# A change to a kernel

A Trainium2 kernel in raw Bass. Each change is traced through the code before it is run; then its result is given, and at the end why.

## The inputs

From the reference program:

~~~python
kernel_name = 'mk_perceiver_d2_seqx_r2_0c2e60'
~~~

The reference program's inputs, by name, type and shape:

~~~text
x: float32 [4, 128, 512]
ctx_1024: float32 [4, 2048, 512]
L0_xattn_Wq: float32 [512, 512]
L0_xattn_bq: float32 [512]
L0_xattn_Wk: float32 [512, 512]
L0_xattn_bk: float32 [512]
L0_xattn_Wv: float32 [512, 512]
L0_xattn_bv: float32 [512]
L0_xattn_Wo: float32 [512, 512]
L0_xattn_bo: float32 [512]
L0_attn_W_in: float32 [2320, 512]
L0_attn_conv_w: float32 [1280, 4]
L0_attn_conv_b: float32 [1280]
L0_attn_dt_bias: float32 [16]
L0_attn_A_log: float32 [16]
L0_attn_D_param: float32 [16]
L0_attn_norm_w: float32 [1024]
L0_attn_W_out: float32 [512, 1024]
L0_ffn_gate_w: float32 [8, 512]
L0_ffn_gate_b: float32 [8]
L0_ffn_expert_bias: float32 [8]
L0_ffn_w1: float32 [8, 512, 2048]
L0_ffn_b1: float32 [8, 2048]
L0_ffn_w2: float32 [8, 2048, 512]
L0_ffn_b2: float32 [8, 512]
L1_xattn_w_q: float32 [512, 512]
L1_xattn_b_q: float32 [512]
L1_xattn_w_kv: float32 [512, 1024]
L1_xattn_b_kv: float32 [1024]
L1_xattn_w_out: float32 [512, 512]
L1_xattn_b_out: float32 [512]
L1_attn_Wq: float32 [512, 512]
L1_attn_bq: float32 [512]
L1_attn_Wk: float32 [512, 512]
L1_attn_bk: float32 [512]
L1_attn_Wv: float32 [512, 512]
L1_attn_bv: float32 [512]
L1_attn_Wo: float32 [512, 512]
L1_attn_bo: float32 [512]
L1_ffn_gate_w: float32 [8, 512]
L1_ffn_w_gate: float32 [8, 256, 512]
L1_ffn_w_up: float32 [8, 256, 512]
L1_ffn_w_down: float32 [8, 512, 256]
~~~

## The kernel

This version passes the check below. Parts that the changes do not touch are left out, as marked.

~~~python
from contextlib import ExitStack
import math
import concourse.bass as bass
from concourse import mybir
F32 = mybir.dt.float32
ALU = mybir.AluOpType
ACT = mybir.ActivationFunctionType
AX = mybir.AxisListType
P = 128
B = 4
T = B * P
D = 512
KD = D // P
# ... lines 14 to 17 left out
H = 16
DK = D // H
G = H // 4
DI = 1024
NS = 128
HD = 64
CB = (DI + 2 * NS) // P
TAPS = 4
# ... lines 26 to 31 stand in the diff
IB = I1 // P
MASK = 1.0e12
EPS = 1e-5
COL = {}
# ... lines 36 to 44 left out
for _name, _w in (("bo0", D), ("bv1", D), ("bo1", D), ("bv2", D), ("bo2", D),
# ... lines 46 to 50 left out
class Tiles:
    def __init__(self, sems, plan, banks=8):
        self.ready, self.read = sems[0], {"act": sems[1], "dve": sems[2]}
# ... lines 54 to 56 left out
        for n, (key, reader) in enumerate(plan):
# ... lines 58 to 62 left out
    def bank(self, key):
        return self.number[key] % self.banks
    def wait_free(self, pe, key):
        n = self.number[key] - self.banks
        if n >= 0:
            old = self.keys[n]
            pe.wait_ge(self.read[self.reader[old]], self.count[old])
    def wait_ready(self, eng, key):
        eng.wait_ge(self.ready, self.number[key] + 1)
    def wait_read(self, eng, key):
        eng.wait_ge(self.read[self.reader[key]], self.count[key])
    def signal(self, key):
        return self.read[self.reader[key]]
def build(nc, a, out):
    ctx = ExitStack()
    with ctx:
        def sb(name, shape):
            return ctx.enter_context(nc.sbuf_tensor(name, shape, F32))
        def sem(name):
            return ctx.enter_context(nc.semaphore(name))
# ... lines 83 to 87 left out
        X = sb("X", [P, B, D])
        xn = sb("xn", [P, B, D])
        cols = sb("cols", [P, NCOL])
        bv0 = sb("bv0", [P, D])
        heads_of = sb("heads_of", [P, 4])
        ident = sb("ident", [P, P])
        ones8 = sb("ones8", [E, P])
        ramp8 = sb("ramp8", [P, E])
        stats = sb("stats", [P, B, 6])
        mv = sb("mv", [P, B, 2])
        small = sb("small", [P, 8, B])
        gat = sb("gat", [P, 6, B * E])
        topv = sb("topv", [P, 4, B])
        onehot = sb("onehot", [P, B, E])
        choice = sb("choice", [P, B, E])
        csum_blk = sb("csum_blk", [P, B * NZB, KD])
        csum = sb("csum", [P, KD, B])
        negmax = sb("negmax", [P, 2, 4])
# ... lines 106 to 111 stand in the diff
        sb("fence", [P, (OVERLAY + 32) // 4])
        ctx_raw = overlay("ctx_raw", 36 * KB, [P, NZB, KD, ZB])
        ctx_hi = overlay("ctx_hi", 4 * KB, [P, NZB, KD, ZB], F32R)
        ctx_lo = overlay("ctx_lo", 36 * KB, [P, NZB, KD, ZB], F32R)
        KT_hi = [overlay(f"KT_hi{n}", (68 + 16 * n) * KB, [P, Z], F32R) for n in range(2)]
        KT_lo = [overlay(f"KT_lo{n}", (76 + 16 * n) * KB, [P, Z], F32R) for n in range(2)]
        w_raw = overlay("w_raw", 84 * KB, [P, 2, KD, D])
        V = [overlay(f"V{n}", (100 + 16 * n) * KB, [P, ZC, 2 * P]) for n in range(2)]
        xnT0 = overlay("xnT0", 116 * KB, [P, KD, T])
        wq0 = overlay("wq0", 124 * KB, [P, KD, D])
        probs = overlay("probs", 132 * KB, [P, Z])
        probsT = overlay("probsT", 140 * KB, [P, 4, 4, P])
        w_hi = overlay("w_hi", 148 * KB, [P, 2, KD, D], F32R)
        w_lo = overlay("w_lo", 164 * KB, [P, 2, KD, D], F32R)
# ... lines 126 to 129 left out
        xnT = overlay("xnT", 136 * KB, [P, KD, T])
# ... lines 131 to 134 left out
        causal = overlay("causal", 174 * KB, [P, 4, P])
# ... lines 136 to 145 left out
        def part(at, *shape, dt_p=P):
            n = math.prod(shape)
            assert at * 512 + n <= ARENA, (at, shape)
            v = arena[0:dt_p, at * 512:at * 512 + n]
            if len(shape) == 2:
                v = v.rearrange("p (a b) -> p a b", a=shape[0])
            if len(shape) == 3:
                v = v.rearrange("p (a b c) -> p a b c", a=shape[0], b=shape[1])
            return v
# ... lines 155 to 173 left out
        w2q = [part(at, 4, D) for at in (27, 31, 56, 60)]
# ... lines 175 to 177 left out
        put = part(40, T)
        y_tile = part(41, D)
        slot_row = part(42, T)
        slot_diag = part(43, B, P)
        b2 = part(44, D, dt_p=E)
        onehotT = part(45, T, dt_p=E)
        wqA, wkA, wvA, woA, ctx_head = (part(at, KD, D) for at in (17, 21, 48, 52, 64))
        wqB, wkB, wvB, woB = (part(4 * n, KD, D) for n in range(4))
# ... lines 186 to 192 stand in the diff
        o1 = part(64, B, D)
        wg = [part(at, KD, I1) for at in (17, 48)]
        wu = [part(at, KD, I1) for at in (19, 50)]
        wd = [part(at, IB, D) for at in (21, 52)]
        xsT = [part(25 + 4 * n, KD, T) for n in range(2)]
        sgF = [part(33 + 2 * n, IB, T) for n in range(2)]
        huF = [part(37 + 2 * n, IB, T) for n in range(2)]
        ps = ctx.enter_context(nc.psum_tensor("ps", [P, 8, 512], F32))
        def col(name, i=0):
            return cols[:, COL[name][0] + i:COL[name][0] + i + 1]
        def row(name):
            return rows[:, ROW[name][0]:ROW[name][1]]
# ... lines 205 to 209 left out
        dve_step = sem("dve_step")
# ... lines 211 to 215 left out
        s3 = [sem("s3_ready"), sem("s3_act"), sem("s3_dve")]
# ... lines 217 to 272 left out
        wD_loaded = sem("wD_loaded")
        wE_loaded = sem("wE_loaded")
        o_ready = sem("o_ready")
        sm_scaled = sem("sm_scaled")
# ... lines 277 to 283 stand in the diff
        choiceT_ready = sem("choiceT_ready")
        choice_row = sem("choice_row")
        spread = sem("spread")
        xs_ready = sem("xs_ready")
# ... lines 288 to 294 left out
        def turn_plan(st):
            return [((st, "turn", b), "act") for b in range(B)]
# ... lines 297 to 305 left out
        for n, (b, q) in enumerate(SEG):
            plan2 += [(("seg", b, q), "act")]
            if n % 4 == 3:
                plan2 += [(("y", b, 0), "dve"), (("y", b, 1), "dve")]
        plan2 += [(("gturn", b, f), "act") for b in range(B) for f in range(2)]
        plan2 += [(("mo", b), "dve") for b in range(B)]
# ... lines 312 to 333 stand in the diff
        def value_tiles(i):
            i = i % H
            return ([i], 1) if i < 8 else ([], 0) if i < 12 else ([2 * i - 24, 2 * i - 23], 0)
        PROLOGUE = NZB + ZC // 2
# ... lines 338 to 342 left out
        def _(sp):
            def wait_in_loop(semaphore, value):
                sp.wait_ge(semaphore, value)
                sp.sem_inc(sp_waited, 1)
            sp.dma_start(X[:], a["x"].rearrange("b p d -> p b d")).then_inc(x_loaded, 16)
# ... lines 348 to 360 left out
            for dst, src in ((w_xbc, "w_xbc"), (w_zdt, "w_zdt"), (w_out, "w_out")):
                sp.dma_start(dst, a[src]).then_inc(wB_loaded, 16)
# ... lines 363 to 372 left out
            sp.wait_ge(tiles2.read["dve"], tiles2.count[("mo", B - 1)])
            sp.dma_start(b2, a["b2"]).then_inc(b2_loaded, 16)
            for dst, src in ((ctx_head, "ctx_head"), (wqA, "wqA"), (wkA, "wkA"), (wvA, "wvA"), (woA, "woA")):
                sp.dma_start(dst, a[src]).then_inc(wD_loaded, 16)
# ... lines 377 to 387 left out
            for dst, src in ((wqB, "wqB"), (wkB, "wkB"), (wvB, "wvB"), (woB, "woB")):
                sp.dma_start(dst, a[src]).then_inc(wE_loaded, 16)
            sp.wait_ge(tiles3.ready, tiles3.number[("o3", B - 1)] + 1)
# ... lines 391 to 397 left out
            sp.dma_start(out.rearrange("b p d -> p b d"), X[:]).then_inc(stored, 16)
            sp.wait_ge(stored, 16)
        @block.gpsimd
        def _(pool):
# ... lines 402 to 411 left out
            for r in range(4):
                pool.wait_ge(consts_made, 5 + r)
                pool.memset(heads_of[r * DK:(r + 1) * DK, r:r + 1], 1.0).then_inc(consts_made, 1)
# ... lines 415 to 421 left out
            def split_queries(n, q):
                mask = heads_of[:].unsqueeze(2).to_broadcast([P, 4, P])
                pool.sem_inc(pool_step, 1)
                pool.tensor_tensor(q_hi[:], q, mask, ALU.mult).then_inc(q_hi_made, 1)
                pool.wait_ge(q_hi_made, n + 1)
                pool.sem_inc(pool_step, 1)
                pool.tensor_tensor(q_lo[:], q, q_hi[:].bitcast(F32), ALU.subtract).then_inc(q_rest_made, 1)
# ... lines 429 to 460 left out
            pool.iota(own[:], [[0, 8]], base=0, channel_multiplier=1, allow_small_or_imprecise_dtypes=True)\
                .then_inc(masks_made, 1)
            pool.wait_ge(tiles2.ready, tiles2.number[("o0", B - 1)] + 1)
# ... lines 464 to 466 left out
        def _(act):
            steps = [0]
            def step(ins):
                steps[0] += 1
                ins.then_inc(act_step, 1)
                act.wait_ge(act_step, steps[0])
            def rstd_start(n):
                act.wait_ge(var_ready[n], 1)
                step(act.activation(small[:, 1], small[:, 0], ACT.Ln))
# ... lines 476 to 485 stand in the diff
                act.activation(w_hi[:, n], w_raw[:, n], ACT.Copy).then_inc(w_hi_made, 1)
            turn_read(tiles1, "n0", xnT0)
            act.wait_ge(consts_loaded, 32)
            def k_rounded(tile, g, j):
                act.wait_ge(kv_tile, tile + 1)
                act.activation(KT_hi[g % 2][:, j * ZB:(j + 1) * ZB], ps[:, 7], ACT.Identity, bias=col("bk0", g))\
                   .then_inc(kv_hi, 1)
            def exps(s, i):
                act.wait_ge(max_ready, s + 1)
                act.wait_ge(turned, 4 * s + 4)
                for c in range(2):
                    act.activation(probs[:, c * 1024:(c + 1) * 1024],
                                   ps[:, 2 * c:2 * c + 2].rearrange("p a z -> p (a z)"), ACT.Exp,
                                   bias=negmax[:, i % 2, 0:1], accum_out=rsum[:, (i // 4) % 2, i % 4, c:c + 1])\
# ... lines 500 to 538 left out
            for m in range(CB):
                tiles2.wait_ready(act, ("xbc", m))
                act.activation(preb[:, m, :, TAPS - 1:], ps[:, tiles2.bank(("xbc", m))].rearrange("p (b t) -> p b t", b=B),
                               ACT.Copy).then_inc(tiles2.read["act"], 1)
            act.wait_ge(dt_in, 1)
            act.activation(dts[:, 2], dts[:, 1], ACT.Exp, scale=-1.0).then_inc(dt_step_act, 1)
            act.wait_ge(dt_in, 2)
            act.activation(dts[:, 4], dts[:, 3], ACT.Ln).then_inc(dt_step_act, 1)
            act.activation(rinv[:, 0], row("a_log"), ACT.Exp).then_inc(dt_step_act, 1)
# ... lines 548 to 559 left out
            for b in range(B):
                for f in range(2):
                    tiles2.wait_ready(act, ("xt", b, f))
                    act.activation(xtok[:, b, f * 512:(f + 1) * 512], ps[:, tiles2.bank(("xt", b, f))],
                                   ACT.Copy).then_inc(tiles2.read["act"], 1)
            for n, (b, q) in enumerate(SEG):
# ... lines 566 to 568 left out
                act.activation(decay[:, n % 4], ps[:, tiles2.bank(("seg", b, q))], ACT.Exp)\
                   .then_inc(tiles2.read["act"], 1)
# ... lines 571 to 573 left out
            act.sem_inc(sq_ready, 1)
            act.wait_ge(dt_in, 3)
            step(act.activation(small[:, 6], small[:, 5], ACT.Ln))
            act.activation(small[:, 6], small[:, 6], ACT.Exp, scale=-0.5).then_inc(sq_ready, 1)
            for b in range(B):
                for f in range(2):
                    tiles2.wait_ready(act, ("gturn", b, f))
                    act.activation(gT[:, 4 * f:4 * f + 4, b * P:(b + 1) * P],
                                   ps[:, tiles2.bank(("gturn", b, f))].rearrange("p (k t) -> p k t", k=4),
                                   ACT.Copy).then_inc(tiles2.read["act"], 1)
# ... lines 584 to 586 left out
            act.activation(onehotT, ps[0:E, tiles2.bank("oneT")], ACT.Copy).then_inc(tiles2.read["act"], 1)
            def tile_tokens(t):
                act.wait_ge(gathered, t + 1)
                act.activation(xg, ps[:, 3].rearrange("p (k s) -> p k s", k=KD), ACT.Copy).then_inc(xg_ready, 1)
            tile_tokens(0)
            with act.Fori(0, TILES) as t:
                for q in range(4):
                    act.wait_ge(h_quarter, t * 4 + q + 1)
                    act.wait_ge(quarter_done, t * 4 + q + 3)
                    for m in range(4):
                        ins = act.activation(hT[q % 2][:, m], ps[:, q % 2, m * P:(m + 1) * P], ACT.Relu,
                                             bias=w1q[q][:, KD * FQ + m:KD * FQ + m + 1])
                    ins.then_inc(h_written, 1)
                tile_tokens(t + 1)
            def small_attention(st, norm, kbias, wait_w):
                rstd_start(norm)
                turn_read(tiles3, "n" + st, xnT)
                for m in range(G):
                    tiles3.wait_ready(act, ("k" + st, m))
                    act.activation(kT[:, m], ps[:, tiles3.bank(("k" + st, m))], ACT.Identity,
                                   bias=col(kbias, m)).then_inc(tiles3.read["act"], 1)
                if st == "3":
                    tiles3.wait_ready(act, "row0")
                    for m in range(G):
# ... lines 611 to 635 stand in the diff
            rstd_start(5)
            turn_read(tiles3, "n5", xnT)
            act.wait_ge(choice_ready, 1)
            act.activation(topv[:, 1], topv[:, 0], ACT.Sigmoid).then_inc(choice_ready, 1)
            tiles3.wait_ready(act, "choiceT")
            act.activation(choiceT[:], ps[0:E, tiles3.bank("choiceT")], ACT.Copy).then_inc(tiles3.read["act"], 1)
# ... lines 642 to 648 left out
        def _(dve):
            steps = [0]
            def step(ins):
                steps[0] += 1
                ins.then_inc(dve_step, 1)
                dve.wait_ge(dve_step, steps[0])
            def last_step(ins):
                steps[0] += 1
                ins.then_inc(dve_step, 1)
# ... lines 658 to 662 left out
            def layernorm(n):
# ... lines 664 to 669 left out
                dve.tensor_scalar(small[:, 0], mv[:, :, 1], EPS, None, ALU.add).then_inc(var_ready[n], 1)
                dve.wait_ge(rstd_guess[n], 1)
                newton(small[:, 0], small[:, 1], small[:, 2])
                for b in range(B):
                    dve.tensor_scalar(xn[:, b], X[:, b], mv[:, b, 0:1], small[:, 1, b:b + 1],
                                      ALU.subtract, ALU.mult).then_inc(xn_ready[n], 1)
            def add_output(tiles, st, bias=None):
# ... lines 677 to 680 left out
                for b in range(B):
                    tiles.wait_ready(dve, (st, b))
                    ins = dve.tensor_tensor(X[:, b], ps[:, tiles.bank((st, b))], X[:, b], ALU.add)
                    ins.then_inc(tiles.read["dve"], 1)
                tiles.wait_read(dve, (st, B - 1))
# ... lines 686 to 688 left out
            for n in range(2):
                dve.wait_ge(w_hi_made, n + 1)
                dve.tensor_tensor(w_lo[:, n], w_raw[:, n], w_hi[:, n].bitcast(F32), ALU.subtract).then_inc(w_split, 1)
            dve.wait_ge(consts_loaded, 32)
            for m in range(G):
                tiles1.wait_ready(dve, ("q0", m))
                dve.tensor_scalar(xn[:, :, m * P:(m + 1) * P],
                                  ps[:, tiles1.bank(("q0", m))].rearrange("p (b t) -> p b t", b=B), col("bq0", m), QSCALE,
                                  ALU.add, ALU.mult).then_inc(tiles1.read["dve"], 1)
            tiles1.wait_read(dve, ("q0", G - 1))
            def k_rest(k, g, j):
                dve.wait_ge(kv_hi, k + 1)
                o = slice(j * ZB, (j + 1) * ZB)
                dve.scalar_tensor_tensor(KT_lo[g % 2][:, o], ps[:, 7], col("bk0", g), KT_hi[g % 2][:, o].bitcast(F32),
                                         ALU.add, ALU.subtract).then_inc(kv_read, 1)
            def v_read(tile, v, pair):
                dve.wait_ge(kv_tile, tile + 1)
                dve.tensor_tensor(V[pair][:, 2 * v:2 * v + 2], ps[:, 7].rearrange("p (c d) -> p c d", c=2),
                                  bv0[:, pair * 2 * P:(pair + 1) * 2 * P].unsqueeze(1).to_broadcast([P, 2, 2 * P]),
                                  ALU.add).then_inc(kv_read, 1)
            def context_sum(batch, n):
                j, k = n // 2, slice(n % 2 * 2, n % 2 * 2 + 2)
                dve.wait_ge(ctx_loaded[j], batch * 16 + 16)
                dst = csum_blk[:, j, k] if isinstance(batch, int) else \
                    csum_blk[:, bass.ds(batch * NZB + j, 1), k].rearrange("p o k -> p (o k)")
                dve.tensor_reduce(dst, ctx_raw[:, j, k], AX.X, ALU.add).then_inc(ctx_summed, 1)
# ... lines 715 to 726 left out
            def group_output(n, g, batch):
# ... lines 728 to 734 left out
                dst = xn[:, batch, g * P:(g + 1) * P] if isinstance(batch, int) else \
                    xn[:, bass.ds(batch, 1), g * P:(g + 1) * P].rearrange("p o t -> p (o t)")
                dve.tensor_tensor(dst.rearrange("p (h d) -> p h d", h=4),
                                  ps[:, 6, g % 2 * P:(g % 2 + 1) * P].rearrange("p (h d) -> p h d", h=4),
                                  osum[:, 2].unsqueeze(2).to_broadcast([P, 4, DK]), ALU.mult).then_inc(o_written, 1)
# ... lines 740 to 847 left out
            for b in range(B):
# ... lines 849 to 852 left out
                for f in range(2):
# ... lines 854 to 856 left out
                    ins.then_inc(tiles2.read["dve"], 1)
# ... lines 858 to 860 left out
            dve.tensor_scalar(small[:, 5], small[:, 4], 1.0 / DI, EPS, ALU.mult, ALU.add).then_inc(dt_in, 1)
# ... lines 862 to 868 left out
            def gating(tiles, st, bias):
                for b in range(B):
                    tiles.wait_ready(dve, (st, b))
                    o = slice(b * E, (b + 1) * E)
                    src = ps[:, tiles.bank((st, b)), 0:E]
# ... lines 874 to 877 left out
                    ins.then_inc(tiles.read["dve"], 1)
                tiles.wait_read(dve, (st, B - 1))
# ... lines 880 to 922 left out
            dve.scalar_tensor_tensor(rank[:, 1], rank[:, 0], float(P), R, ALU.mult, ALU.add)\
               .then_inc(tiles2.read["dve"], 1)
# ... lines 925 to 928 left out
            dve.tensor_tensor(slot_diag, ident[:].unsqueeze(1).to_broadcast([P, B, P]),
                              slot[:].unsqueeze(2).to_broadcast([P, B, P]), ALU.mult).then_inc(diag_ready, 1)
            def pick_tile():
                dve.tensor_tensor(pick, count[:].unsqueeze(1).to_broadcast([P, B, P]),
                                  slot[:].unsqueeze(2).to_broadcast([P, B, P]), ALU.is_equal).then_inc(pick_ready, 1)
# ... lines 934 to 937 left out
            dve.tensor_copy(slot_row, ps[:, tiles2.bank("slot_row")]).then_inc(tiles2.read["dve"], 1)
            tiles2.wait_read(dve, "slot_row")
            put_tile()
            with dve.Fori(0, TILES) as t:
                dve.wait_ge(gathered, t + 1)
                dve.wait_ge(pick_ready, t + 1)
                dve.tensor_scalar(slot[:], slot[:], -float(P), None, ALU.add).then_inc(tile_step, 1)
# ... lines 945 to 951 left out
                dve.tensor_scalar(own[:, 0:1], own[:, 0:1], float(P), None, ALU.add).then_inc(tile_step, 1)
                dve.wait_ge(tile_step, t * 2 + 2)
                put_tile()
            for b in range(B):
                dve.tensor_copy(X[:, b], ps[:, 4 + b]).then_inc(y_added, 1)
            dve.wait_ge(y_added, B)
            def small_attention(st, norm, qbias, vbias, obias):
                layernorm(norm)
                for m in range(G):
                    tiles3.wait_ready(dve, ("q" + st, m))
# ... lines 962 to 1025 stand in the diff
            dve.sem_inc(csum_ready, 1)
            small_attention("3", 3, "bq1", "bv1", "bo1")
            small_attention("4", 4, "bq2", "bv2", "bo2")
            layernorm(5)
            gating(tiles3, "gate1", False)
            dve.sem_inc(choice_ready, 1)
            dve.wait_ge(choice_ready, 2)
            step(dve.tensor_tensor(choice[:], gat[:, 1].rearrange("p (b e) -> p b e", b=B),
                                   topv[:, 1].unsqueeze(2).to_broadcast([P, B, E]), ALU.mult))
            dve.sem_inc(choice_ready, 1)
# ... lines 1036 to 1052 left out
            for b in range(B):
                dve.tensor_copy(X[:, b], ps[:, 4 + b]).then_inc(y_added, 1)
        @block.tensor
        def _(pe):
            def turn(tiles, st, src, wait):
                for b in range(B):
                    wait(b)
                    tiles.wait_free(pe, (st, "turn", b))
                    for k in range(KD):
                        ins = pe.transpose(ps[:, tiles.bank((st, "turn", b)), k * P:(k + 1) * P],
                                           src[:, b, k * P:(k + 1) * P], ident[:])
                    ins.then_inc(tiles.ready, 1)
            def by_channel(tiles, key, w, m, xT, width=P):
                tiles.wait_free(pe, key)
# ... lines 1067 to 1069 left out
                ins.then_inc(tiles.ready, 1)
            def by_token(tiles, key, xT, b, w, lo, hi, chunks=KD):
                tiles.wait_free(pe, key)
# ... lines 1073 to 1075 left out
                ins.then_inc(tiles.ready, 1)
            pe.sem_inc(kv_read, 1)
            pe.sem_inc(probs_ready, 2)
            pe.sem_inc(turned, 4)
            pe.sem_inc(probsT_read["act"], 1)
            pe.sem_inc(probsT_read["dve"], 1)
            pe.sem_inc(o_written, 2)
            pe.sem_inc(quarter_done, NW)
            pe.sem_inc(h_written, 4)
            pe.sem_inc(y_written, 1)
            pe.sem_inc(combined, 1)
            pe.sem_inc(expert_done, 2)
            pe.sem_inc(spread, 2)
            pe.sem_inc(hu_ready, 4)
            pe.wait_ge(consts_made, 9)
            turn(tiles1, "n0", xn, lambda b: pe.wait_ge(xn_ready[0], b + 1))
            tiles1.wait_read(pe, ("n0", "turn", B - 1))
# ... lines 1093 to 1146 left out
            def head(s, i, n, tile, before=True, scores=True, project=True, more_values=True):
                vt, pair = value_tiles(i)
                vt = vt if more_values else []
# ... lines 1150 to 1200 left out
            for b in range(B):
                for f in range(2):
                    key = ("xt", b, f)
# ... lines 1204 to 1210 left out
            for b in range(B):
                tiles2.wait_free(pe, ("gt", b))
                pe.matmul(ps[:, tiles2.bank(("gt", b)), 0:P], conv[:, CB - 2, b * P:(b + 1) * P],
                          conv[:, CB - 1, b * P:(b + 1) * P], start=True, stop=True).then_inc(tiles2.ready, 1)
            for n, (b, q) in enumerate(SEG):
                key = ("seg", b, q)
                pe.wait_ge(seg_ready, n + 1)
                tiles2.wait_free(pe, key)
# ... lines 1219 to 1221 left out
                ins.then_inc(tiles2.ready, 1)
                if n % 4 == 3:
                    pe.wait_ge(dtx_ready, b + 1)
                    for f in range(2):
# ... lines 1226 to 1232 left out
                        ins.then_inc(tiles2.ready, 1)
            for b in range(B):
                pe.wait_ge(gated_ready, B + b + 1)
                for f in range(2):
                    key = ("gturn", b, f)
                    tiles2.wait_free(pe, key)
# ... lines 1239 to 1241 left out
                    ins.then_inc(tiles2.ready, 1)
# ... lines 1243 to 1245 left out
            turn(tiles2, "n2", xn, lambda b: pe.wait_ge(xn_ready[2], b + 1))
            tiles2.wait_read(pe, ("n2", "turn", B - 1))
# ... lines 1248 to 1257 left out
            ins.then_inc(tiles2.ready, 1)
# ... lines 1259 to 1261 left out
            ins.then_inc(tiles2.ready, 1)
# ... lines 1263 to 1288 left out
            pe.matmul(ps[:, tiles2.bank("slot_row")], ones[:], slot_diag.rearrange("p b t -> p (b t)"),
                      start=True, stop=True).then_inc(tiles2.ready, 1)
# ... lines 1291 to 1312 left out
            def small_attention(st, norm, wq, wk, wv, wo, kvT):
                turn(tiles3, "n" + st, xn, lambda b: pe.wait_ge(xn_ready[norm], b + 1))
                tiles3.wait_read(pe, ("n" + st, "turn", B - 1))
                pe.wait_ge(*((wD_loaded, 5 * 16) if st == "3" else (wE_loaded, 4 * 16)))
                for m in range(G):
                    by_channel(tiles3, ("q" + st, m), wq, m, xnT)
                for m in range(G):
                    by_channel(tiles3, ("k" + st, m), wk, m, kvT)
                for b in range(B):
                    by_token(tiles3, ("v" + st, b), kvT, b, wv, 0, D)
                if st == "3":
                    pe.wait_ge(csum_ready, 1)
                    tiles3.wait_free(pe, "row0")
                    for m in range(G):
                        for k in range(KD):
                            ins = pe.matmul(ps[:, tiles3.bank("row0"), m * B:(m + 1) * B],
                                            wv[:, k, m * P:(m + 1) * P], csum[:, k], start=(k == 0), stop=(k == KD - 1))
# ... lines 1330 to 1342 stand in the diff
                            ins = pe.matmul(ps[:, tiles3.bank(key), g * P:(g + 1) * P],
# ... lines 1344 to 1372 stand in the diff
            turn(tiles3, "n5", xn, lambda b: pe.wait_ge(xn_ready[5], b + 1))
            tiles3.wait_read(pe, ("n5", "turn", B - 1))
            g1 = cols[:, COL["gate1"][0]:COL["gate1"][1]].rearrange("p (k e) -> p k e", k=KD)
            for b in range(B):
                by_token(tiles3, ("gate1", b), xnT, b, g1, 0, E)
            pe.wait_ge(choice_ready, 3)
            tiles3.wait_free(pe, "choiceT")
            for b in range(B):
                ins = pe.transpose(ps[0:E, tiles3.bank("choiceT"), b * P:(b + 1) * P], choice[:, b], ident[:])
            ins.then_inc(tiles3.ready, 1)
            tiles3.wait_read(pe, "choiceT")
            for b in range(B):
                pe.matmul(ps[:, 4 + b], ident[:], X[:, b], start=True, stop=True)
# ... lines 1386 to 1461 left out
~~~

## The check

Each version is built for the chip and then run in the instruction-level simulator with its race detector on. The run must end, and the outputs must be finite and agree with the reference within bounds. A version can fail by a data race, a semaphore race, a deadlock, NaN or inf, wrong values, a read of memory that it has not written, or a refusal by the build. The simulator fills memory that was never written with NaN and refuses most reads of bytes that still belong to an earlier tile. The race detector takes semaphore waits and drains, with what follows from them, as order. Queue order serves between TensorE's matmuls and transposes, except in the row-tile case below; on another engine it does not order a compute instruction's write after an earlier compute instruction's read, whatever the distance. It also counts as data races, when nothing orders them, two engines on one PSUM bank and 32-partition quadrant, reads included; two matmuls from different row tiles of one tiling mode into one bank and quadrant; and two Pool instructions in which different Q7 cores both read or both write the same 16 partitions, the cores being counted from each operand's start partition. A wait on an engine's compute instruction covers its earlier compute instructions. Most reads of SBUF or PSUM bytes last written under another tensor's name are refused, padding included.

## Change 1, to the kernel above

~~~diff
--- before.py
+++ after.py
@@ -26,6 +26,7 @@
 E = 8
 FF = 2048
 FQ = FF // 4
+LAG = 2
 MORE = (T - 1) // P
 TILES = E + MORE
 I1 = 256
@@ -106,6 +107,8 @@
         rsum = sb("rsum", [P, 2, 4, 2])
         osum = sb("osum", [P, 3, 4])
         rinv = sb("rinv", [P, 4, H])
+        row_max = sb("row_max", [P, 2, 4, 4])
+        sums = sb("sums", [P, 2, 2, H])
         KB = 1024
         OVERLAY = 184 * KB
         overlay_at = -(-nc.sbuf_base // 32) * 32
@@ -186,7 +189,7 @@
         qT = part(25, G, T)
         kT = part(29, G, T)
         vt = part(33, B, D)
-        v0 = part(37, B, D)
+        v2 = part(33, B, 2 * D)
         sc = part(41, 4, 4 * P)
         pr = part(56, 4, 4 * P)
         prT = part(60, 4, 4 * P)
@@ -277,7 +280,7 @@
         sm_exp = sem("sm_exp")
         sm_probs = sem("sm_probs")
         csum_ready = sem("csum_ready")
-        attn_ready = [sem("attn_readyA"), sem("attn_readyB"), sem("attn_readyC")]
+        attn_ready = sem("attn_ready")
         row0_written = sem("row0_written")
         wF_loaded = [sem("wF_loaded0"), sem("wF_loaded1")]
         choice_ready = sem("choice_ready")
@@ -312,22 +315,25 @@
         plan2 += turn_plan("n2") + [(("gate0", b), "dve") for b in range(B)]
         plan2 += [("rank", "dve"), ("oneT", "act"), ("slot_row", "dve")]
         tiles2 = Tiles(s2, plan2)
+        def attention_steps():
+            groups = [(b, r) for b in range(B) for r in range(4)]
+            for n in range(B * 4 + LAG + 1):
+                valued = [b for b in range(B) if n == 4 * b + 4 + LAG]
+                yield groups[n:n + 1], groups[n - LAG:n - LAG + 1] if n >= LAG else [], valued
         def small_plan(st):
             p = turn_plan("n" + st) + [(("q" + st, m), "dve") for m in range(G)]
             p += [(("k" + st, m), "act") for m in range(G)] + [(("v" + st, b), "dve") for b in range(B)]
             if st == "3":
                 p += [("row0", "act")]
-            for b in range(B):
-                for g in range(G):
-                    p += [(("s" + st, b, g), "dve")]
-                    p += [(("t" + st, b, g), "act")]
-                p += [(("pv" + st, b), "dve")]
-                if st == "4":
-                    p += [(("pw" + st, b), "dve")]
+            for scored, turned_, valued in attention_steps():
+                p += [(("s" + st,) + x, "dve" if st == "3" else "act") for x in scored]
+                p += [(("t" + st,) + x, "act") for x in turned_]
+                p += [(("pv" + st, b, f), "dve") for b in valued for f in range(1 if st == "3" else 2)]
             return p + turn_plan("a" + st) + [(("o" + st, b), "dve") for b in range(B)]
         plan3 = small_plan("3") + small_plan("4") + turn_plan("n5")
         plan3 += [(("gate1", b), "dve") for b in range(B)] + [("choiceT", "act")]
         tiles3 = Tiles(s3, plan3)
+        LAST = 4 * B + LAG + 1
         SM = 0.5
         QSCALE = 1.0 / math.sqrt(DK)
         NORMS = ["n0", "n1", "n2", "n3", "n4", "n5"]
@@ -476,10 +482,12 @@
                 act.activation(small[:, 1], small[:, 1], ACT.Exp, scale=-0.5).then_inc(rstd_guess[n], 1)
             def turn_read(tiles, st, dst):
                 for b in range(B):
-                    tiles.wait_ready(act, (st, "turn", b))
-                    act.activation(dst[:, :, b * P:(b + 1) * P],
-                                   ps[:, tiles.bank((st, "turn", b))].rearrange("p (k t) -> p k t", k=KD),
-                                   ACT.Copy).then_inc(tiles.read["act"], 1)
+                    turn_read_one(tiles, st, dst, b)
+            def turn_read_one(tiles, st, dst, b):
+                tiles.wait_ready(act, (st, "turn", b))
+                act.activation(dst[:, :, b * P:(b + 1) * P],
+                               ps[:, tiles.bank((st, "turn", b))].rearrange("p (k t) -> p k t", k=KD),
+                               ACT.Copy).then_inc(tiles.read["act"], 1)
             rstd_start(0)
             act.wait_ge(w_loaded, 16)
             for n in range(2):
@@ -611,25 +619,42 @@
                         ins = act.activation(row0v[:, m], ps[:, tiles3.bank("row0"), m * B:(m + 1) * B],
                                              ACT.Identity, bias=col("bv1x", m), scale=1.0 / Z)
                     ins.then_inc(tiles3.read["act"], 1)
+                base = 0 if st == "3" else B * G
+                for scored, turned_, _ in attention_steps():
+                    for b, r in scored:
+                        n = b * 4 + r
+                        act.wait_ge(sm_scaled, base + n + 1)
+                        if n >= 4:
+                            tiles3.wait_ready(act, ("t" + st, b - 1, r))
+                            if st == "4":
+                                act.wait_ge(sm_probs, n - 3)
+                        if st == "3":
+                            if r == 0 and b >= 2:
+                                tiles3.wait_read(act, ("pv3", b - 2, 0))
+                            for g in range(G):
+                                h = 4 * g + r
+                                ins = act.activation(pr[:, n % 4, g * P:(g + 1) * P], sc[:, n % 4, g * P:(g + 1) * P],
+                                                     ACT.Exp, bias=row_max[:, 1, n % 4, g:g + 1],
+                                                     accum_out=sums[:, b % 2, 0, h:h + 1])
+                            ins.then_inc(sm_exp, 1)
+                        else:
+                            bank = tiles3.bank(("s4", b, r))
+                            for g in range(G):
+                                ins = act.activation(pr[:, n % 4, g * P:(g + 1) * P], ps[:, bank, g * P:(g + 1) * P],
+                                                     ACT.Exp, bias=row_max[:, 1, n % 4, g:g + 1])
+                            ins.then_inc(tiles3.read["act"], 1)
+                    for b, r in turned_:
+                        tiles3.wait_ready(act, ("t" + st, b, r))
+                        if b >= 1:
+                            tiles3.wait_ready(act, ("pv" + st, b - 1, 0 if st == "3" else 1))
+                        act.activation(prT[:, r], ps[:, tiles3.bank(("t" + st, b, r))], ACT.Copy)\
+                           .then_inc(tiles3.read["act"], 1)
                 for b in range(B):
-                    for g in range(G):
-                        n = b * G + g
-                        base = 0 if st == "3" else B * G
-                        act.wait_ge(sm_scaled, base + n + 1)
-                        if n >= 1 or st == "4":
-                            act.wait_ge(sm_probs, base + n)
-                        act.activation(pr[:, n % 4], sc[:, n % 4], ACT.Exp).then_inc(sm_exp, 1)
-                        tiles3.wait_ready(act, ("t" + st, b, g))
-                        if n >= 4:
-                            tiles3.wait_ready(act, ("pv" + st, b - 1) if st == "3" else ("pw" + st, b - 1))
-                        act.activation(prT[:, n % 4], ps[:, tiles3.bank(("t" + st, b, g))], ACT.Copy)\
-                           .then_inc(tiles3.read["act"], 1)
-                turn_read(tiles3, "a" + st, xnT)
-                if st == "3":
-                    tiles3.wait_read(act, ("a3", "turn", B - 1))
-                    for m in range(G):
-                        ins = act.activation(xnT[:, m, 0:T:P], row0v[:, m], ACT.Copy)
-                    ins.then_inc(row0_written, 1)
+                    turn_read_one(tiles3, "a" + st, xnT, b)
+                    if st == "3":
+                        tiles3.wait_read(act, ("a3", "turn", b))
+                        act.activation(xnT[:, :, b * P:b * P + 1], row0v[:, :, b:b + 1], ACT.Copy)\
+                           .then_inc(row0_written, 1)
             row0v = small[:, 4:8]
             small_attention("3", 3, "bk1", 9)
             small_attention("4", 4, "bk2", 9)
@@ -962,64 +987,83 @@
                     dve.tensor_scalar(qT[:, m], ps[:, tiles3.bank(("q" + st, m))], col(qbias, m),
                                       1.0 if st == "3" else QSCALE, ALU.add, ALU.mult)\
                        .then_inc(tiles3.read["dve"], 1)
+                S4 = lambda v: v.rearrange("p (h z) -> p h z", h=4)
+                def heads(v):
+                    return v.rearrange("p (h d) -> p h d", h=H)
+                def halves(b, n):
+                    return v2[:, b].rearrange("p (h n d) -> p h n d", h=H, n=2)[:, :, n]
                 for b in range(B):
                     tiles3.wait_ready(dve, ("v" + st, b))
-                    dve.tensor_tensor(vt[:, b], ps[:, tiles3.bank(("v" + st, b))], row(vbias), ALU.add)\
+                    dst = heads(vt[:, b]) if st == "3" else halves(b, 0)
+                    dve.tensor_tensor(dst, heads(ps[:, tiles3.bank(("v" + st, b))]), heads(row(vbias)), ALU.add)\
                        .then_inc(tiles3.read["dve"], 1)
                 if st == "4":
                     tiles3.wait_read(dve, ("v4", B - 1))
-                    last_step(dve.tensor_copy(v0, vt))
-                    dve.wait_ge(dve_step, steps[0])
-                    dve.memset(v0[0:1], 0.0).then_inc(o_ready, 1)
-                S4 = lambda v: v.rearrange("p (h z) -> p h z", h=4)
-                base = 0 if st == "3" else B * G
-                for b in range(B):
-                    for g in range(G):
-                        n = b * G + g
-                        tiles3.wait_ready(dve, ("s" + st, b, g))
-                        src = ps[:, tiles3.bank(("s" + st, b, g))]
-                        s4, mx = sc[:, n % 4], negmax[:, n % 2]
-                        if st == "3":
-                            step(dve.tensor_tensor(S4(s4), S4(src), causal[:], ALU.add))
-                            step(dve.tensor_reduce(mx, S4(s4), AX.X, ALU.max))
-                            dve.tensor_tensor(S4(s4), S4(s4), mx.unsqueeze(2).to_broadcast([P, 4, P]),
-                                              ALU.subtract).then_inc(sm_scaled, 1)
-                        else:
-                            step(dve.tensor_reduce(mx, S4(src), AX.X, ALU.max))
-                            dve.tensor_tensor(S4(s4), S4(src), mx.unsqueeze(2).to_broadcast([P, 4, P]),
-                                              ALU.subtract).then_inc(sm_scaled, 1)
-                        dve.wait_ge(sm_scaled, base + n + 1)
-                        dve.sem_inc(tiles3.read["dve"], 1)
-                        dve.wait_ge(sm_exp, base + n + 1)
-                        dve.tensor_reduce(rinv[:, 0, g:H:4], S4(pr[:, n % 4]), AX.X, ALU.add)
-                        dve.tensor_reduce(rinv[:, 1, g:H:4], S4(pr[:, n % 4])[:, :, 1:P], AX.X, ALU.add)\
-                           .then_inc(sm_probs, 1)
-                    dve.wait_ge(sm_probs, base + (b + 1) * G)
-                    step(dve.reciprocal(rinv[:, 2], rinv[:, 0]))
-                    def heads(v):
-                        return v.rearrange("p (h d) -> p h d", h=H)
-                    tiles3.wait_ready(dve, ("pv" + st, b))
-                    src = ps[:, tiles3.bank(("pv" + st, b))]
+                    for b in range(B):
+                        ins = dve.tensor_copy(halves(b, 1), halves(b, 0))
+                    step(ins)
+                    for b in range(B):
+                        ins = dve.memset(halves(b, 1)[0:1], 0.0)
+                    ins.then_inc(o_ready, 1)
+                def wait_exps(b, r):
                     if st == "3":
-                        ins = dve.tensor_tensor(heads(xn[:, b]), heads(src),
-                                                rinv[:, 2].unsqueeze(2).to_broadcast([P, H, DK]), ALU.mult)
-                        ins.then_inc(tiles3.read["dve"], 1)
+                        dve.wait_ge(sm_exp, b * 4 + r + 1)
                     else:
-                        step(dve.tensor_tensor(rinv[:, 3], rinv[:, 1], rinv[:, 2], ALU.mult))
-                        step(dve.tensor_scalar(rinv[:, 3], rinv[:, 3], 1e-9, None, ALU.max))
-                        step(dve.reciprocal(rinv[:, 1], rinv[:, 3]))
-                        step(dve.scalar_tensor_tensor(rinv[:, 3], rinv[:, 1], SM, rinv[:, 2], ALU.mult, ALU.mult))
-                        step(dve.tensor_scalar(rinv[:, 2], rinv[:, 2], SM, None, ALU.mult))
-                        dve.tensor_tensor(heads(o1[:, b]), heads(src),
+                        tiles3.wait_read(dve, ("s4", b, r))
+                def score_maxima(b, r):
+                    n = b * 4 + r
+                    tiles3.wait_ready(dve, ("s" + st, b, r))
+                    if n >= 4:
+                        wait_exps(b - 1, r)
+                    src = S4(ps[:, tiles3.bank(("s" + st, b, r))])
+                    if st == "3":
+                        dve.tensor_tensor(S4(sc[:, n % 4]), src, causal[:], ALU.add).then_inc(tiles3.read["dve"], 1)
+                        src = S4(sc[:, n % 4])
+                        tiles3.wait_read(dve, ("s3", b, r))
+                    step(dve.tensor_reduce(row_max[:, 0, n % 4], src, AX.X, ALU.max))
+                    dve.tensor_scalar(row_max[:, 1, n % 4], row_max[:, 0, n % 4], -1.0, None, ALU.mult)\
+                       .then_inc(sm_scaled, 1)
+                def score_sums(b, r):
+                    n = b * 4 + r
+                    wait_exps(b, r)
+                    some, all_ = sums[:, b % 2, 1, r:H:4], sums[:, b % 2, 0, r:H:4]
+                    step(dve.tensor_reduce(some, S4(pr[:, n % 4])[:, :, 1:P], AX.X, ALU.add))
+                    dve.tensor_tensor(all_, some, S4(pr[:, n % 4])[:, :, 0], ALU.add).then_inc(sm_probs, 1)
+                def outputs(b):
+                    own_sums = sums[:, b % 2]
+                    if st == "3":
+                        dve.wait_ge(sm_exp, b * 4 + 4)
+                        step(dve.reciprocal(rinv[:, 2], own_sums[:, 0]))
+                        tiles3.wait_ready(dve, ("pv3", b, 0))
+                        dve.tensor_tensor(heads(xn[:, b]), heads(ps[:, tiles3.bank(("pv3", b, 0))]),
                                           rinv[:, 2].unsqueeze(2).to_broadcast([P, H, DK]), ALU.mult)\
                            .then_inc(tiles3.read["dve"], 1)
-                        tiles3.wait_ready(dve, ("pw4", b))
-                        dve.tensor_tensor(heads(xn[:, b]), heads(ps[:, tiles3.bank(("pw4", b))]),
-                                          rinv[:, 3].unsqueeze(2).to_broadcast([P, H, DK]), ALU.mult)\
-                           .then_inc(tiles3.read["dve"], 1)
-                        tiles3.wait_read(dve, ("pw4", b))
-                        step(dve.tensor_tensor(xn[:, b], xn[:, b], o1[:, b], ALU.add))
-                        dve.sem_inc(attn_ready[1], 1)
+                        return
+                    dve.wait_ge(sm_probs, b * 4 + 4)
+                    step(dve.reciprocal(rinv[:, 2], own_sums[:, 0]))
+                    step(dve.tensor_tensor(rinv[:, 3], own_sums[:, 1], rinv[:, 2], ALU.mult))
+                    step(dve.tensor_scalar(rinv[:, 3], rinv[:, 3], 1e-9, None, ALU.max))
+                    step(dve.reciprocal(rinv[:, 1], rinv[:, 3]))
+                    step(dve.scalar_tensor_tensor(rinv[:, 3], rinv[:, 1], SM, rinv[:, 2], ALU.mult, ALU.mult))
+                    step(dve.tensor_scalar(rinv[:, 2], rinv[:, 2], SM, None, ALU.mult))
+                    for f in range(2):
+                        hs, o = slice(8 * f, 8 * f + 8), slice(f * 256, (f + 1) * 256)
+                        tiles3.wait_ready(dve, ("pv4", b, f))
+                        src = ps[:, tiles3.bank(("pv4", b, f))].rearrange("p (h n d) -> p h n d", h=8, n=2)
+                        for n, dst, factor in ((0, o1, 2), (1, xn, 3)):
+                            ins = dve.tensor_tensor(dst[:, b, o].rearrange("p (h d) -> p h d", h=8), src[:, :, n],
+                                                    rinv[:, factor, hs].unsqueeze(2).to_broadcast([P, 8, DK]), ALU.mult)
+                        ins.then_inc(tiles3.read["dve"], 1)
+                    tiles3.wait_read(dve, ("pv4", b, 1))
+                    dve.tensor_tensor(xn[:, b], xn[:, b], o1[:, b], ALU.add).then_inc(attn_ready, 1)
+                for n in range(LAST):
+                    if n < 4 * B:
+                        score_maxima(n // 4, n % 4)
+                    if st == "4" and 1 <= n <= 4 * B:
+                        score_sums((n - 1) // 4, (n - 1) % 4)
+                    for b in range(B):
+                        if n == 4 * b + 4 + LAG:
+                            outputs(b)
                 add_output(tiles3, "o" + st, obias)
             step(dve.tensor_reduce(csum[:].rearrange("p k b -> p b k"),
                                    csum_blk[:].rearrange("p (b n) k -> p b k n", b=B), AX.X, ALU.add))
@@ -1330,13 +1374,8 @@
                     ins.then_inc(tiles3.ready, 1)
                 tiles3.wait_read(pe, ("q" + st, G - 1))
                 tiles3.wait_read(pe, ("k" + st, G - 1))
-                tiles3.wait_read(pe, ("v" + st, B - 1))
-                if st == "4":
-                    pe.wait_ge(o_ready, 1)
-                base = 0 if st == "3" else B * G
-                for b in range(B):
-                    for r in range(4):
-                        n = b * G + r
+                for scored, turned_, valued in attention_steps():
+                    for b, r in scored:
                         key = ("s" + st, b, r)
                         tiles3.wait_free(pe, key)
                         for g in range(G):
@@ -1344,29 +1383,41 @@
                                             qT[r * DK:(r + 1) * DK, g, b * P:(b + 1) * P],
                                             kT[r * DK:(r + 1) * DK, g, b * P:(b + 1) * P], start=True, stop=True)
                         ins.then_inc(tiles3.ready, 1)
+                    for b, r in turned_:
                         key = ("t" + st, b, r)
-                        pe.wait_ge(sm_exp, base + n + 1)
+                        if st == "3":
+                            pe.wait_ge(sm_exp, b * 4 + r + 1)
+                        else:
+                            tiles3.wait_read(pe, ("s4", b, r))
                         tiles3.wait_free(pe, key)
                         for g in range(G):
                             ins = pe.transpose(ps[:, tiles3.bank(key), g * P:(g + 1) * P],
-                                               pr[:, n % 4, g * P:(g + 1) * P], ident[:])
+                                               pr[:, r, g * P:(g + 1) * P], ident[:])
                         ins.then_inc(tiles3.ready, 1)
-                    tiles3.wait_read(pe, ("t" + st, b, G - 1))
-                    for name, val in (("pv", vt),) + ((("pw", v0),) if st == "4" else ()):
-                        key = (name + st, b)
-                        tiles3.wait_free(pe, key)
-                        for h in range(H):
-                            ins = pe.matmul(ps[:, tiles3.bank(key), h * DK:(h + 1) * DK],
-                                            prT[:, h % 4, (h // 4) * P:(h // 4 + 1) * P],
-                                            val[:, b, h * DK:(h + 1) * DK], start=True, stop=True)
-                        ins.then_inc(tiles3.ready, 1)
+                    for b in valued:
+                        if b == 0:
+                            tiles3.wait_read(pe, ("v" + st, B - 1))
+                            if st == "4":
+                                pe.wait_ge(o_ready, 1)
+                        tiles3.wait_read(pe, ("t" + st, b, 3))
+                        val, parts = (vt, 1) if st == "3" else (v2, 2)
+                        w = parts * DK
+                        for f in range(parts):
+                            key = ("pv" + st, b, f)
+                            tiles3.wait_free(pe, key)
+                            for n, h in enumerate(range(f * H // parts, (f + 1) * H // parts)):
+                                ins = pe.matmul(ps[:, tiles3.bank(key), n * w:(n + 1) * w],
+                                                prT[:, h % 4, (h // 4) * P:(h // 4 + 1) * P],
+                                                val[:, b, h * w:(h + 1) * w], start=True, stop=True)
+                            ins.then_inc(tiles3.ready, 1)
                 if st == "3":
-                    turn(tiles3, "a3", xn, lambda b: tiles3.wait_read(pe, ("pv3", b)))
-                    pe.wait_ge(row0_written, 1)
+                    turn(tiles3, "a3", xn, lambda b: tiles3.wait_read(pe, ("pv3", b, 0)))
                 else:
-                    turn(tiles3, "a4", xn, lambda b: pe.wait_ge(attn_ready[1], b + 1))
-                    tiles3.wait_read(pe, ("a4", "turn", B - 1))
+                    turn(tiles3, "a4", xn, lambda b: pe.wait_ge(attn_ready, b + 1))
                 for b in range(B):
+                    tiles3.wait_read(pe, ("a" + st, "turn", b))
+                    if st == "3":
+                        pe.wait_ge(row0_written, b + 1)
                     by_token(tiles3, ("o" + st, b), xnT, b, wo, 0, D)
             small_attention("3", 3, wqA, wkA, wvA, woA, ctx_head)
             small_attention("4", 4, wqB, wkB, wvB, woB, xnT)
~~~

### Trace

1. Hunks in order.
   - `LAG = 2` is new.
   - `row_max` [P,2,4,4] and `sums` [P,2,2,H] are new SBUF tensors, 128 + 256 bytes per partition.
   - `v0` gives way to `v2 = part(33, B, 2 * D)`.
   - `attn_ready` becomes one semaphore.
   - `attention_steps` and a new `small_plan` set the order of tiles3.
   - `turn_read` is split into `turn_read_one`.
   - ACT takes exp with a bias tile. In stage 4 it reads PSUM directly. It writes row 0 once per batch.
   - DVE is split into `score_maxima`, `score_sums` and `outputs`.
   - PE is pipelined, and stage 4 fuses pv and pw into two tiles, 64 columns per head.

2. Step generator. n runs 0..18. Scored is group n for n<16. Turned is `groups[n-LAG:n-LAG+1]`: group 0 at n=2, group 15 at n=17, empty at n=18. Valued is b at n=6, 10, 14, 18. The last turn of batch b is group 4b+3, at step 4b+5, one step before its values. `LAST` = 19 covers n=18 on DVE. Every key is planned once. Per stage the totals are 16+16+4 and 16+16+8, as before, so later keys keep their banks.

3. Does each reader follow the plan order, since the read counts are cumulative? ACT does scored then turned, which matches s (act, stage 4 only) then t. DVE stage 3 reads s3(n), then pv at n=4b+6. Stage 4 DVE reads only pv4 in this part. PE signals s, t, pv in plan order. The counts line up.

4. Bank reuse, stage 4. The sequence is s0 s1 s2 t0 s3 t1 s4 t2 s5 t3 s6 t4 pv0a pv0b s7 t5 s8 t6 s9 t7 s10 t8. pv0a (index 12) waits for s3, and pv0b for t1. s10 (index 20) waits for pv0a, which DVE reads at its n=6, before it needs s7. t8 waits for pv0b. Stage 3: t8 (index 20) waits for pv0, again DVE n=6. No PE wait depends on later PE work.

5. Could ACT and PE block each other at step 6? ACT group 4 waits `wait_ready(act, ("pv"+st, b-1, ...))` before writing prT[:,0]. PE issues t(1,0), then pv(0), whose `wait_read(pe, ("t"+st, 0, 3))` is met by ACT step 5. In stage 4 DVE `score_sums(7)` at n=8 needs exp 7, which follows ACT's turned group 4 and so needs pv(0), which PE issues without DVE n=8. Exp 4 waits `sm_probs` ≥ 1, which DVE posts at n=1. Exp 15 waits for 12, posted at n=12. Stage 3 exp 8 waits for the read of pv3(0), DVE n=6. The cycle suspected does not exist.

6. Reuse of pr. Exp n rewrites pr[:, n%4] after t of group n-4 is ready. In stage 4 it also waits for the DVE sums, `act.wait_ge(sm_probs, n - 3)`. Stage 3 has no DVE reader of pr. Entering stage 4, ACT has already waited for every t3. PE reads `pr[:, r]`, and r equals n%4.

7. Reuse of sc and row_max. `score_maxima` calls `wait_exps(b - 1, r)` before writing, so the exp that read slot n%4 has finished, and DVE's own negation came before that exp through `sm_scaled`. At stage 4's n<4, the stage 3 `outputs(3)` wait on `sm_exp` 16 covers it. Base is 16 for stage 4, and stage 3 posts 16. The reduce is stepped before the negation reads it.

8. Two engines on one PSUM bank. In stage 4 DVE reduces s4, and ACT then reads the same bank. ACT waits `sm_scaled`, posted after the stepped reduce, so the reads do not overlap, and the reader "act" frees the bank for PE with the DVE read already behind it. Scores use row tile r only within one bank, as each (b, r) has its own key. A bank is refilled only after its reader's count, so no ordering rests on queue order across row tiles.

9. sums. In stage 3 `accum_out` fills [b%2, 0, h] with h=4g+r. Batch 2 reuses slot 0 after pv3(0) was read, which follows the stepped reciprocal. In stage 4 `r:H:4` picks 4g+r. `some` is stepped before the sum that reads it. `outputs(b)` waits `sm_probs` 4b+4, posted by n=4b+4. Batch 2 first writes at n=9, after `outputs(0)`'s stepped reads at n=6.

10. rinv[:, 2] is read by the unstepped multiply in stage 3 `outputs`. Does the next reciprocal race it? `score_maxima` runs between them and waits `wait_read(dve, ("s3", b, r))`, whose cumulative count includes the earlier pv3. For batches 2 and 3, s3(3,3) at n=15 serves. Stage 4 ends each batch with `wait_read(dve, ("pv4", b, 1))`.

11. v2. 4096 floats take units 33..40; sc starts at 41. `halves(b, 0)` is [P,16,32] at stride 64. The copies into halves 1 follow `wait_read(dve, ("v4", B - 1))`. `step(ins)` on the last copy covers the earlier ones, and the memsets then post `o_ready`. PE waits for v and `o_ready` before b=0's values. Stage 3's PE reads of vt are behind DVE's wait for pv3(3) ready. All bytes stay in the arena tensor.

12. Layout of fused values. The rhs is `val[:, b, h*64:(h+1)*64]` and the output is n*64 for eight heads, 512 columns, one bank, as the Trainium skill's PSUM page allows. Each start=True matmul has its own columns and accumulates nothing later. DVE splits (h n d) with n=0 to o1 using factor 2 and n=1 to xn using factor 3, which are the old pv and pw roles. The final add follows a wait. Each multiply has one PSUM input.

13. Softmax value. Exp(x + (-max)) replaces the separate subtraction. A fully masked row would give one repeated value and exp(0), and row 0 is replaced by row0v anyway. Masked entries give zero.

14. Row 0 and the output matmuls. ACT waits `wait_read(act, ("a3", "turn", b))` and then writes one column, [P,4,1] to [P,4,1]. PE waits `row0_written` b+1. ACT writing columns of b+1 while PE reads b touches disjoint bytes. In stage 4 `attn_ready` rises once per batch, matching b+1. xn is next rewritten by `layernorm`, after the o tiles are ready.

15. prT into stage 4: ACT's first write follows its wait on a3 turns, which PE issued after pv3(3). Space grows by 384 bytes; several allocations are left out, so no total can be formed. Left-out lines might name old keys or `attn_ready[0]`; nothing printed does.

16. Weighing. No printed line leaves an access unordered or a wait unmet. The riskiest new access is ACT's exp straight from the s4 bank beside DVE's maximum, closed by `act.wait_ge(sm_scaled, base + n + 1)`. Next is the prT overwrite, closed by the wait on pv of b-1. The forecast is a pass, with residual doubt in space and unseen lines.

Verdict before the run: it passes the check (chance of passing: 87 in 100).

### Result

The version passed the check.

## Why change 1 passed

A near version failed with a data race:

~~~text
RaceCondition: Single-core race (core 0)
READ(arena_67) without proper synchronization with prior op WRITE(arena_67) which is Activation instruction #747, but this READ is only synchronized with Activation instructions through #746.
Prior Instruction I-1633 : ACT Activation wait:S[sm_scaled]>=17 out=[dt.float32@arena_67_set+28672:[[34816, 128], [1, 128]]] in=[dt.float32@ps_set+2560:[[4096, 128], [1, 128]], dt.float32@row_max_set+16:[[32, 128], [1, 1]], 1, 0] func=ActivationFunctionType.Exp 
[cut]
~~~

From that version to this one:

~~~diff
--- before.py
+++ after.py
@@ -644,5 +644,4 @@
                                                      ACT.Exp, bias=row_max[:, 1, n % 4, g:g + 1])
                             ins.then_inc(tiles3.read["act"], 1)
-                            act.sem_inc(sm_exp, 1)
                     for b, r in turned_:
                         tiles3.wait_ready(act, ("t" + st, b, r))
@@ -1007,10 +1006,14 @@
                         ins = dve.memset(halves(b, 1)[0:1], 0.0)
                     ins.then_inc(o_ready, 1)
-                base = 0 if st == "3" else B * G
+                def wait_exps(b, r):
+                    if st == "3":
+                        dve.wait_ge(sm_exp, b * 4 + r + 1)
+                    else:
+                        tiles3.wait_read(dve, ("s4", b, r))
                 def score_maxima(b, r):
                     n = b * 4 + r
                     tiles3.wait_ready(dve, ("s" + st, b, r))
                     if n >= 4:
-                        dve.wait_ge(sm_exp, base + n - 3)
+                        wait_exps(b - 1, r)
                     src = S4(ps[:, tiles3.bank(("s" + st, b, r))])
                     if st == "3":
@@ -1023,5 +1026,5 @@
                 def score_sums(b, r):
                     n = b * 4 + r
-                    dve.wait_ge(sm_exp, base + n + 1)
+                    wait_exps(b, r)
                     some, all_ = sums[:, b % 2, 1, r:H:4], sums[:, b % 2, 0, r:H:4]
                     step(dve.tensor_reduce(some, S4(pr[:, n % 4])[:, :, 1:P], AX.X, ALU.add))
@@ -1372,5 +1375,4 @@
                 tiles3.wait_read(pe, ("q" + st, G - 1))
                 tiles3.wait_read(pe, ("k" + st, G - 1))
-                base = 0 if st == "3" else B * G
                 for scored, turned_, valued in attention_steps():
                     for b, r in scored:
@@ -1384,5 +1386,8 @@
                     for b, r in turned_:
                         key = ("t" + st, b, r)
-                        pe.wait_ge(sm_exp, base + b * 4 + r + 1)
+                        if st == "3":
+                            pe.wait_ge(sm_exp, b * 4 + r + 1)
+                        else:
+                            tiles3.wait_read(pe, ("s4", b, r))
                         tiles3.wait_free(pe, key)
                         for g in range(G):
~~~

The easiest place to break is the stage 4 signal that exp has filled `pr[:, n % 4]`. PE transposes that slot, and DVE sums it.

In this version the last of the four exps carries `ins.then_inc(tiles3.read["act"], 1)`. Both readers wait on that count: PE with `tiles3.wait_read(pe, ("s4", b, r))`, DVE through `wait_exps`. By the check's rule, a wait on an engine's compute instruction covers its earlier compute instructions, so all four writes are covered.

The near version had the same attached increment, but its readers waited on `sm_exp`, raised in stage 4 by a bare `act.sem_inc(sm_exp, 1)` after the exps. The Trainium skill's PSUM page says a sequencer-only increment follows dispatch of earlier instructions, not their completion.

The message fits. I-1633 waits `sm_scaled` >= 17 (base 16 plus 1) and reads `row_max_set+16`, so it is the g = 0 exp of stage 4's first group. The read was ordered only through Activation #746, one short of #747. The reader is cut; likely it is PE's transpose or DVE's `score_sums`. Stage 3 was sound in both, since `ins.then_inc(sm_exp, 1)` sits on the exp.

On a chip the skill's rule allows a stale read of `pr`; not run.

The trace in hindsight. The forecast was right. No step examined the decisive edge in full. Step 7 used `wait_exps(b - 1, r)` to say the exp "has finished", but only for `sc` and `row_max`. Step 6 covered overwriting `pr`, not reading it after the write. No step quoted PE's `wait_read(pe, ("s4", b, r))` or noted that its increment sits on the activation.
Step 3's "Stage 4 DVE reads only pv4 in this part" is false: DVE also reduces each `s4` tile. Step 8 states this; only pv4 adds to DVE's read count.
The pass settles, for the simulator, step 15's doubts about space and old names. Step 13's "Masked entries give zero" rested on the left-out contents of `causal`.

To carry over. When a change moves a consumer to a new completion signal, check that the increment is attached to the producing activation or to a later compute instruction of its engine, or is a `sem_inc` behind that engine's wait on it or a drain, or follows from such a signal through another engine's wait, and trace the read after write as well as the buffer's reuse.
